# A change to a kernel

A Trainium2 kernel in Tile for eight cores. Each change is traced through the code before it is run; then its result is given, and at the end why.

## The inputs

From the reference program:

~~~python
kernel_name = 'mk_macaron_d1_jaxref_r4_a535d3'
~~~

The reference program's inputs, by name, type and shape, before any split over the cores:

~~~text
L0_attn_x: bfloat16 [1, 4096, 256]
L0_attn_WQ: bfloat16 [16, 16, 256]
L0_attn_WK: bfloat16 [16, 16, 256]
L0_attn_WV: bfloat16 [16, 16, 256]
L0_attn_WO: bfloat16 [16, 256, 16]
L0_ffn_W_exp: bfloat16 [256, 1024]
L0_ffn_b_exp: bfloat16 [1024]
L0_ffn_up_weights: bfloat16 [10, 512, 2, 2]
L0_ffn_up_bias: bfloat16 [1024]
L0_ffn_down_weights: bfloat16 [10, 512, 2, 2]
L0_ffn_W_con: bfloat16 [1024, 256]
L0_ffn_b_con: bfloat16 [256]
L0_ffn_down_bias: bfloat16 [256]
~~~

## The kernel

This version passes the check below.

~~~python
import numpy as np
import ml_dtypes
from concourse import mybir
import concourse.bass as bass
BF = mybir.dt.bfloat16
F32 = mybir.dt.float32
AF = mybir.ActivationFunctionType
ALU = mybir.AluOpType
GROUP = [list(range(8))]
ALL8 = ("core_a", "core_b", "hbm")
EPS = 1e-5
def input_shard_spec():
    return {
        "L0_ffn_W_exp": (None, ALL8),
        "L0_ffn_b_exp": (ALL8,),
        "L0_ffn_up_bias": (ALL8,),
    }
def _bf(a):
    return np.ascontiguousarray(a).astype(ml_dtypes.bfloat16)
def _tables():
    p = np.arange(64)
    i = np.arange(128)
    rep = np.zeros((64, 14, 128), np.float32)
    for k in range(7):
        for ik in range(2):
            rep[:, 2 * k + ik, :] = ((p[:, None] >> k) == (i[None, :] >> (k + 1))) & (((i[None, :] >> k) & 1) == ik)
    msk = np.zeros((64, 128), np.float32)
    off = 0
    for k in range(7):
        s = 1 << k
        msk[:, off:off + s] = (p[:, None] & (s - 1)) == np.arange(s)[None, :]
        off += s
    fold = np.concatenate([rep.reshape(64, -1), msk], axis=1)
    ident = np.eye(128, dtype=np.float32)
    hmask = ((i[:, None] // 16) == np.arange(8)[None, :]).astype(np.float32)
    gen = np.concatenate([ident, hmask], axis=1)
    r = np.arange(128)
    causal = np.zeros((8, 128, 16), np.float32)
    sel = np.zeros((8, 128, 8), np.float32)
    for c in range(8):
        causal[c] = r[:, None] <= (16 * c + np.arange(16))[None, :]
        sel[c, :, c] = 1.0
    core = np.concatenate([causal, sel], axis=2)
    e16 = np.zeros((16, 8, 128), np.float32)
    for b in range(8):
        e16[b, b, :] = 1.0
        e16[8 + b, b, :] = 1.0
    return _bf(fold), _bf(gen), _bf(core), _bf(e16.reshape(16, 1024))
def _zero_fill(eng, ap):
    eng.memset(ap, 0.0)
def kernel(tc, ins, outs):
    nc = tc.nc
    v, s, g, pe = nc.vector, nc.scalar, nc.gpsimd, nc.tensor
    ET = mybir.EngineType
    x = ins["L0_attn_x"]
    out = outs[0]
    t_fold, t_gen, t_core, t_e16 = _tables()
    d_fold = nc.inline_tensor(t_fold, name="c_fold")
    d_gen = nc.inline_tensor(t_gen, name="c_gen")
    d_core = nc.inline_tensor(t_core, name="c_core")
    d_e16 = nc.inline_tensor(t_e16, name="c_esel")
    pid = nc.partition_id()
    with (
        tc.sbuf_pool(name="w", bufs=1) as wp,
        tc.sbuf_pool(name="a", bufs=2) as ap,
        tc.psum_pool(name="ps", bufs=2) as pp,
    ):
        def big():
            return pp.tile([128, 1536], F32, name="psS", tag="S", bufs=2)
        def misc(dt=F32, tag="m"):
            return pp.tile([128, 512 if dt == F32 else 1024], dt, name="psM", tag=tag, bufs=1)
        def bcast(dst, src, pat="R p f -> S p R f", **kw):
            return (dst, src, pat, kw)
        def gather(*items):
            with tc.collective(replica_groups=GROUP, shared_outs=[d[:] for d, _, _, _ in items], sems=len(items)) as cc:
                incs = [cc.remote_dma_broadcast_einops(d[:], sr, remote_sem=r, repeat=pat, **kw)
                        for r, (d, sr, pat, kw) in zip(cc.sems, items)]
                for r, inc, (d, _, _, _) in zip(cc.sems, incs, items):
                    cc.wait_inc(r, inc, acquire=[d[:]])
        wlo = wp.tile([64, 2, 7, 4], BF, name="wlo")
        for ud, nm in enumerate(("up", "down")):
            srcv = ins[f"L0_ffn_{nm}_weights"][0:7].rearrange("k (c p) a b -> c p k (a b)", c=8)
            nc.sync.dma_start(out=wlo[:, ud, :, :], in_=srcv[bass.ds(pid, 1)].rearrange("o p k e -> (o p) k e"))
        fold = wp.tile([64, 15 * 128], BF, name="fold")
        s.dma_start(out=fold[:], in_=d_fold[:, :])
        gen = wp.tile([128, 136], BF, name="gen")
        g.dma_start(out=gen[:], in_=d_gen[:, :])
        ident = gen[:, 0:128]
        hmask = gen[:, 128:136]
        wexp = wp.tile([128, 2, 128], BF, name="wexp")
        s.dma_start(out=wexp[:], in_=ins["L0_ffn_W_exp"][:, :].rearrange("(h p) i -> p h i", p=128))
        wexpT = wp.tile([128, 258], BF, name="wexpT")
        g.dma_start(out=wexpT[:, 256:257], in_=ins["L0_ffn_b_exp"][:].unsqueeze(1))
        whi = wp.tile([128, 2, 12, 4], BF, name="whi")
        for ud, nm in enumerate(("up", "down")):
            srcv = ins[f"L0_ffn_{nm}_weights"][7:10].rearrange("k (n p) a b -> p (k n) (a b)", p=128)
            g.dma_start(out=whi[:, ud, :, :], in_=srcv)
        core = wp.tile([128, 24], BF, name="core")
        nc.sync.dma_start(out=core[:], in_=d_core[bass.ds(pid, 1)].rearrange("o p f -> (o p) f"))
        causal = core[:, 0:16]
        sel = core[:, 16:24]
        xt = wp.tile([128, 4, 256], BF, name="xt")
        xv = x[0].rearrange("(i t c u) d -> i t c u d", i=4, t=8, c=8, u=16)
        for i in range(4):
            nc.sync.dma_start(out=xt[:, i, :], in_=xv[i, :, bass.ds(pid, 1), :, :])
        wcon = wp.tile([128, 8, 256], BF, name="wcon", tag="r0")
        g.dma_start(out=wcon[:], in_=ins["L0_ffn_W_con"][:, :].rearrange("(b p) n -> p b n", p=128))
        ub = wp.tile([128, 1], BF, name="ub")
        g.dma_start(out=ub[:], in_=ins["L0_ffn_up_bias"][:].unsqueeze(1))
        wqkv = wp.tile([128, 3, 2, 256], BF, name="wqkv")
        for j, nm in enumerate(("WQ", "WK", "WV")):
            nc.sync.dma_start(out=wqkv[:, j, :, :], in_=ins[f"L0_attn_{nm}"].rearrange("h k d -> (h k) d").rearrange("(m p) d -> p m d", p=128))
        brow = wp.tile([2, 256], BF, name="brow")
        nc.sync.dma_start(out=brow[0:1, :], in_=ins["L0_ffn_b_con"][:].unsqueeze(0))
        nc.sync.dma_start(out=brow[1:2, :], in_=ins["L0_ffn_down_bias"][:].unsqueeze(0))
        esel = wp.tile([16, 1024], BF, name="esel")
        nc.sync.dma_start(out=esel[:], in_=d_e16[:, :])
        won = wp.tile([128, 2, 16, 16], BF, name="won")
        for m in range(2):
            nc.sync.dma_start(out=won[:, m, :, :], in_=ins["L0_attn_WO"][:, 128 * m:128 * (m + 1), :].rearrange("h p v -> p h v"))
        wup = wp.tile([128, 8, 260], BF, name="wup")
        wdn = wp.tile([128, 8, 256], BF, name="wdn")
        bias16 = wp.tile([16, 128], BF, name="bias16")
        ones2 = wp.tile([2, 128], BF, name="ones2")
        expo = wp.tile([128, 4], F32, name="expo")
        hmf = wp.tile([128, 8], F32, name="hmf")
        wT = wp.tile([128, 3, 2, 256], BF, name="wT")
        woT = wp.tile([128, 2, 256], BF, name="woT")
        pdg = [wp.tile([128, 16, 128], BF, name=f"pdg{t}") for t in range(8)]
        x1 = [wp.tile([128, 256], F32, name=f"x1_{i}") for i in range(4)]
        x2 = [wp.tile([128, 256], F32, name=f"x2_{i}") for i in range(4)]
        qm = [wp.tile([128, 2, 8, 128], BF, name=f"qm{i}") for i in range(4)]
        kraw = [wp.tile([128, 8, 256], BF, name=f"kraw{i}") for i in range(4)]
        kall = [wp.tile([128, 2, 8, 128], BF, name=f"kall{i}") for i in range(4)]
        vall = [wp.tile([128, 8, 272], BF, name=f"vall{i}") for i in range(4)]
        xnT1 = [wp.tile([128, 2, 128], BF, name=f"xnT1_{i}") for i in range(4)]
        gT1 = [wp.tile([128, 8, 128], BF, name=f"gT1_{i}") for i in range(4)]
        vl = [wp.tile([128, 16, 17], BF, name=f"vl{i}") for i in range(2)]
        def stats(src, mv):
            st = ap.tile([128, 6], F32, name="st", tag="st")
            v.bn_stats(st[:], src)
            v.bn_aggr(mv, st[:])
        def rstd_of(var, n):
            rs = ap.tile([128, n], F32, name="rs", tag="rs")
            ve = ap.tile([128, n], F32, name="ve", tag="ve")
            v.tensor_scalar(ve[:], var, EPS, None, op0=ALU.add)
            g.tensor_tensor(rs[:], ve[:], expo[:, 0:n], op=ALU.pow)
            return rs
        def norm(src, mean, rs):
            xn = ap.tile([128, 256], BF, name="xn", tag="xn")
            v.tensor_scalar(xn[:], src, mean, rs, op0=ALU.subtract, op1=ALU.mult)
            return xn
        def transp(xn, p):
            for h in range(2):
                pe.transpose(p[:, 128 * h:128 * (h + 1)], xn[:, 128 * h:128 * (h + 1)], ident)
        def two(p):
            return p[:, 0:256].rearrange("p (a b) -> p a b", a=2)
        def up_bank(xnT, ph, q, b0, b1):
            for b in range(b0, b1):
                for h in range(2):
                    pe.matmul(ph[:, 128 * b:128 * (b + 1)], lhsT=wup[:, 4 * q + b, 128 * h:128 * (h + 1)], rhs=xnT[:, h, :],
                              start=(b == 0 and h == 0), stop=False, skip_group_check=True)
            if b1 == 4:
                pe.matmul(ph[:, 0:512], lhsT=bias16[:], rhs=esel[:, 512 * q:512 * (q + 1)], start=False, stop=True, skip_group_check=True)
        def down(gT, py, b0=0, b1=8):
            if b0 == 0:
                pe.matmul(py, lhsT=ones2[:], rhs=brow[:], start=True, stop=False)
            for b in range(b0, b1):
                pe.matmul(py, lhsT=gT[:, b, :], rhs=wdn[:, b, :], start=False, stop=(b == 7))
        wsrc = wp.tile([128, 128], BF, name="wsrc")
        def warm(ps, n):
            for _ in range(n):
                pe.matmul(ps[:, 1024:1152], lhsT=wsrc[:], rhs=wsrc[:], start=True, stop=True, skip_group_check=True)
        with tc.manual_schedule(engines={ET.PE, ET.Activation, ET.DVE, ET.Pool}):
            v.memset(wsrc[:], 1.0)
            idle = big()
            warm(idle, 30)
            s.preload_act_table(AF.Gelu)
            v.memset(ones2[:], 1.0)
            v.memset(expo[:], -0.5)
            for k in range(2):
                v.memset(vl[k][:, :, 16:17], 1.0)
            yT = wp.tile([128, 258], BF, name="yT")
            v.memset(yT[:, 257:258], 0.0)
            wul = wp.tile([128, 260], BF, name="wul")
            v.memset(wul[:, 258:260], 0.0)
            v.tensor_copy(hmf[:], hmask)
            pt = misc(BF)
            for h in range(2):
                pe.transpose(pt[:, 128 * h:128 * (h + 1)], wexp[:, h, :], ident)
            s.copy(wexpT[:, 0:256], pt[:, 0:256])
            mlo = [wp.tile([128, 128], BF, name=f"mlo{u}") for u in range(2)]
            mch = [wp.tile([128, 128], F32, name=f"mch{u}") for u in range(2)]
            mbase = 15 * 128 - 128
            def lowmat(u, fps):
                off = 0
                offs = []
                for k in range(7):
                    S = 1 << k
                    xk = wp.tile([64, S, 4], BF, name=f"xk{u}{k}")
                    v.tensor_tensor(xk[:], fold[:, mbase + S - 1:mbase + 2 * S - 1].unsqueeze(2).broadcast_to([64, S, 4]),
                                    wlo[:, u, k, :].unsqueeze(1).broadcast_to([64, S, 4]), op=ALU.mult)
                    xf = xk[:].rearrange("p b (e i) -> p (b e) i", i=2)
                    for ik in range(2):
                        pe.matmul(fps[:, off:off + 2 * S], lhsT=fold[:, (2 * k + ik) * 128:(2 * k + ik + 1) * 128],
                                  rhs=xf[:, :, ik], start=(ik == 0), stop=(ik == 1))
                    if k < 5:
                        warm(idle, 1)
                    offs.append(off)
                    off += 2 * S
                cur, nxt = mch
                v.tensor_copy(cur[:, 0:2], fps[:, 0:2])
                for k in range(1, 7):
                    S = 1 << k
                    f = fps[:, offs[k]:offs[k] + 2 * S].rearrange("p (l e) -> p e l", e=2)
                    dst = (mlo[u] if k == 6 else nxt)[:, 0:2 * S].rearrange("p (e l) -> p e l", e=2)
                    v.tensor_tensor(dst, f, cur[:, 0:S].unsqueeze(1).broadcast_to([128, 2, S]), op=ALU.mult)
                    cur, nxt = nxt, cur
            lowmat(0, misc(tag="acc"))
            warm(idle, 24)
            h7 = whi[:, :, 0:4, :].rearrange("p u n (e i) -> p u n e i", e=2)
            h8 = whi[:, :, 4:8, :].rearrange("p u n (e i) -> p u n e i", e=2)
            h9 = whi[:, :, 8:12, :].rearrange("p u n (e i) -> p u n e i", e=2)
            chi = wp.tile([128, 2, 8, 8], F32, name="chi")
            c78 = wp.tile([128, 2, 8, 4], F32, name="c78")
            def chipath(u):
                for i9 in range(2):
                    for i8 in range(2):
                        c0 = 2 * i8 + 4 * i9
                        o = c78[:, u, c0:c0 + 2, :].rearrange("p i (b a) -> p i b a", b=2)
                        w7 = h7[:, u, i8 + 2 * i9, :, :].rearrange("p a i -> p i a").unsqueeze(2).broadcast_to([128, 2, 2, 2])
                        w8 = h8[:, u, 2 * i9:2 * i9 + 2, :, i8].rearrange("p a b -> p b a").unsqueeze(1).broadcast_to([128, 2, 2, 2])
                        g.tensor_tensor(o, w7, w8, op=ALU.mult)
                for i9 in range(2):
                    for j9 in range(2):
                        o = chi[:, u, 4 * i9:4 * i9 + 4, 4 * j9:4 * j9 + 4]
                        w9 = h9[:, u, :, j9, i9].unsqueeze(1).broadcast_to([128, 4, 4])
                        g.tensor_tensor(o, c78[:, u, 4 * i9:4 * i9 + 4, :], w9, op=ALU.mult)
            tmpc = wp.tile([128, 2, 8, 8], F32, name="tmpc")
            cown = wp.tile([128, 2, 8], F32, name="cown")
            selu = sel.unsqueeze(1).broadcast_to([128, 8, 8])
            def own(u):
                src = chi[:, u, :, :] if u == 0 else chi[:, u, :, :].rearrange("p a b -> p b a")
                v.tensor_tensor(tmpc[:, u, :, :], src, selu, op=ALU.mult)
                v.tensor_reduce(cown[:, u, :], tmpc[:, u, :, :], axis=mybir.AxisListType.X, op=ALU.add)
            chipath(0)
            for t in range(1, 5):
                _zero_fill(g, pdg[t][:, :, 0:16 * t])
            py = misc()
            pe.matmul(py[:, 0:257], lhsT=mlo[0][:], rhs=wexpT[:, 0:257], start=True, stop=True)
            warm(idle, 16)
            v.tensor_copy(yT[:, 0:257], py[:, 0:257])
            yall = wp.tile([128, 8, 258], BF, name="yall", tag="r1")
            gather(bcast(yall, yT[:]))
            own(0)
            diag = wp.tile([128, 8, 128], BF, name="diag")
            for c in range(8):
                s.activation(diag[:, c, :], ident, AF.Copy, scale=cown[:, 0, c:c + 1])
            chipath(1)
            _zero_fill(g, pdg[5][:, :, 0:80])
            lowmat(1, misc(tag="acc"))
            warm(idle, 36)
            own(1)
            mv1 = wp.tile([128, 4, 2], F32, name="mv1")
            stats(xt[:, 0, :], mv1[:, 0, :])
            rs0 = rstd_of(mv1[:, 0, 1:2], 1)
            pu = misc(tag="acc")
            pbi = misc()
            for c in range(8):
                pe.matmul(pbi[:, 0:1], lhsT=diag[:, c, :], rhs=yall[:, c, 256:257], start=(c == 0), stop=(c == 7))
            for h in range(2):
                for c in range(8):
                    pe.matmul(pu[:, 128 * h:128 * (h + 1)], lhsT=yall[:, c, 128 * h:128 * (h + 1)], rhs=diag[:, c, :], start=(c == 0), stop=(c == 7))
            bsum = wp.tile([128, 1], F32, name="bsum")
            v.tensor_tensor(bsum[:], pbi[:, 0:1], ub[:], op=ALU.add)
            v.tensor_copy(wul[:, 256:257], bsum[:])
            v.tensor_tensor(wul[:, 257:258], bsum[:], wul[:, 256:257], op=ALU.subtract)
            s.copy(wul[:, 0:256], pu[:, 0:256])
            gather(bcast(wup, wul[:]))
            pd = misc(BF)
            pe.transpose(pd[:, 0:128], mlo[1][:], ident)
            mdT = wp.tile([128, 128], BF, name="mdT")
            v.tensor_copy(mdT[:], pd[:, 0:128])
            warm(idle, 14)
            mdl = wp.tile([128, 8, 128], BF, name="mdl")
            for c in range(8):
                if c % 2:
                    s.activation(mdl[:, c, :], mdT[:], AF.Copy, scale=cown[:, 1, c:c + 1])
                else:
                    v.tensor_scalar(mdl[:, c, :], mdT[:], cown[:, 1, c:c + 1], None, op0=ALU.mult)
            xn = norm(xt[:, 0, :], mv1[:, 0, 0:1], rs0[:, 0:1])
            pw = misc(tag="acc")
            for c in range(8):
                pe.matmul(pw[:, 0:256], lhsT=mdl[:, c, :], rhs=wcon[:, c, :], start=(c == 0), stop=(c == 7))
            wdl = wp.tile([128, 256], BF, name="wdl")
            s.copy(wdl[:], pw[:, 0:256])
            gather(bcast(wdn, wdl[:]))
            p = misc(BF)
            transp(xn, p)
            v.tensor_copy(xnT1[0][:], two(p))
            bcol = wp.tile([128, 2, 8], BF, name="bcol")
            v.tensor_copy(bcol[:], wup[:, :, 256:258].rearrange("p b e -> p e b"))
            for i in range(1, 4):
                stats(xt[:, i, :], mv1[:, i, :])
            rs1 = rstd_of(mv1[:, 1:4, 1], 3)
            for t in range(6, 8):
                _zero_fill(g, pdg[t][:, :, 0:16 * t])
            for j in (1, 2, 0):
                pq = misc(BF, tag=("m", "acc")[j % 2])
                for dh in range(2):
                    for m in range(2):
                        pe.transpose(pq[:, 256 * dh + 128 * m:256 * dh + 128 * (m + 1)], wqkv[:, j, m, 128 * dh:128 * (dh + 1)], ident)
                s.copy(wT[:, j, :, :], pq[:, 0:512].rearrange("p (a b) -> p a b", a=2))
            def up_gelu(i):
                ph = big()
                for q in range(2):
                    up_bank(xnT1[i], ph[:, 512 * q:512 * (q + 1)], q, 0, 4)
                    yield
                s.activation(gT1[i][:], ph[:, 0:1024].rearrange("p (a b) -> p a b", a=8), AF.Gelu)
                yield
            pb = misc(BF)
            pe.transpose(pb[0:16, 0:128], bcol[:].rearrange("p e b -> p (e b)"), ident)
            v.tensor_copy(bias16[:], pb[0:16, 0:128])
            ug = [up_gelu(i) for i in range(4)]
            for _ in range(3):
                next(ug[0])
            for i in range(1, 4):
                xn = norm(xt[:, i, :], mv1[:, i, 0:1], rs1[:, i - 1:i])
                p = misc(BF, tag=("m", "acc")[i % 2])
                transp(xn, p)
                v.tensor_copy(xnT1[i][:], two(p))
            def qkv(i, tags=("m", "m")):
                py = misc(tag=tags[0])
                down(gT1[i], py[:, 0:256], 0, 4)
                yield
                down(gT1[i], py[:, 0:256], 4, 8)
                v.scalar_tensor_tensor(x1[i][:], py[:, 0:256], 0.5, xt[:, i, :], op0=ALU.mult, op1=ALU.add)
                mv = ap.tile([128, 2], F32, name="mv", tag="mv")
                stats(x1[i][:], mv[:])
                rs = rstd_of(mv[:, 1:2], 1)
                xn = norm(x1[i][:], mv[:, 0:1], rs[:, 0:1])
                yield
                yield
                yield
                p = misc(BF, tag=tags[1])
                transp(xn, p)
                xnT = ap.tile([128, 2, 128], BF, name="xnT2", tag="xnT2")
                v.tensor_copy(xnT[:], two(p))
                yield
                kl = ap.tile([128, 256], BF, name="kl", tag="kl")
                pk = misc(tag=tags[0])
                for m in range(2):
                    for h in range(2):
                        pe.matmul(pk[:, 128 * m:128 * (m + 1)], lhsT=wT[:, 1, h, 128 * m:128 * (m + 1)], rhs=xnT[:, h, :], start=(h == 0), stop=(h == 1))
                v.tensor_copy(kl[:], pk[:, 0:256])
                yield
                pv = misc(tag=tags[1])
                for h in range(2):
                    pe.matmul(pv[:, 0:256], lhsT=xnT[:, h, :], rhs=wT[:, 2, h, :], start=(h == 0), stop=(h == 1))
                vli = vl[i % 2]
                (s.copy if i < 2 else v.tensor_copy)(vli[:, :, 0:16], pv[:, 0:256].rearrange("p (a b) -> p a b", a=16))
                gather(bcast(kraw[i], kl[:]),
                       bcast(vall[i], vli[:].rearrange("p a b -> p (a b)"), "R (t u) f -> S (R u) t f", sizes=dict(t=8, u=16)))
                yield
                pq = misc(tag=tags[0])
                for m in range(2):
                    for h in range(2):
                        pe.matmul(pq[:, 128 * m:128 * (m + 1)], lhsT=wT[:, 0, h, 128 * m:128 * (m + 1)], rhs=xnT[:, h, :], start=(h == 0), stop=(h == 1))
                ql = ap.tile([128, 2, 128], BF, name="ql", tag="ql")
                v.tensor_copy(ql[:], two(pq))
                for h in range(8):
                    v.tensor_scalar(qm[i][:, :, h, :], ql[:], hmf[:, h:h + 1], None, op0=ALU.mult)
                yield
            def place_k(i):
                for m in range(2):
                    v.tensor_copy(kall[i][:, m, :, :].rearrange("p t (r u) -> p t r u", r=8),
                                  kraw[i][:, :, 128 * m:128 * (m + 1)].rearrange("p r (t u) -> p t r u", t=8))
            def run(gen_, n=99):
                for _ in range(n):
                    if next(gen_, 0) == 0:
                        break
            q0 = qkv(0, ("m", "acc"))
            q1 = qkv(1, ("m", "acc"))
            next(ug[1])
            run(q0, 2)
            run(ug[1])
            run(ug[2])
            run(q0, 2)
            run(q0, 1)
            run(q0, 1)
            run(q1, 2)
            run(q0)
            run(ug[3])
            run(q1, 3)
            s.preload_act_table(AF.Exp)
            run(q1)
            pq = misc(BF)
            for hh in range(2):
                for m in range(2):
                    pe.transpose(pq[:, 256 * hh + 128 * m:256 * hh + 128 * (m + 1)], won[:, m, 8 * hh:8 * (hh + 1), :].rearrange("p a b -> p (a b)"), ident)
            v.tensor_copy(woT[:], pq[:, 0:512].rearrange("p (a b) -> p a b", a=2))
        def units_of(i):
            quads = [(T, qd) for T in range(8 * i) for qd in range(4)]
            full = [("f", i, quads[k:k + 3]) for k in range(0, len(quads), 3)]
            dg = []
            for tt in range(8):
                if 128 - 16 * tt > 64:
                    dg += [("d", i, tt, 0), ("d", i, tt, 1)]
                else:
                    dg += [("d", i, tt, 2)]
            if not full:
                return dg
            res = []
            k = 0
            for a, f in enumerate(full):
                res.append(f)
                want = (a + 1) * len(dg) // len(full)
                res += dg[k:want]
                k = want
            return res
        units = [u for i in range(4) for u in units_of(i)]
        last_of = {}
        first_of = {}
        for a, u in enumerate(units):
            last_of[u[1]] = a
            first_of.setdefault(u[1], a)
        def score(u):
            ps = big()
            i = u[1]
            if u[0] == "f":
                for b, (T, qd) in enumerate(u[2]):
                    m, j = qd // 2, qd % 2
                    pe.matmul(ps[:, 512 * b:512 * (b + 1)], lhsT=kall[T // 8][:, m, T % 8, :], rhs=qm[i][:, m, 4 * j:4 * j + 4, :], start=True, stop=True)
            else:
                tt, mm = u[2], u[3]
                lo = 16 * tt
                n = 128 - lo
                for j in range(2):
                    if mm < 2:
                        pe.matmul(ps[:, 512 * j:512 * j + 4 * n], lhsT=kall[i][:, mm, tt, :], rhs=qm[i][:, mm, 4 * j:4 * j + 4, lo:128], start=True, stop=True)
                    else:
                        pe.matmul(ps[:, 512 * j:512 * j + 8 * n], lhsT=kall[i][:, j, tt, :], rhs=qm[i][:, j, :, lo:128], start=True, stop=True)
            return ps
        def expo_of(u, ps):
            i = u[1]
            if u[0] == "f":
                nb = len(u[2])
                pt = ap.tile([128, 12, 128], BF, name="pt", tag="pt", bufs=4)
                s.activation(pt[:, 0:4 * nb, :], ps[:, 0:512 * nb].rearrange("p (a b) -> p a b", b=128), AF.Exp, scale=0.25)
                return [(T, 4 * qd + a, pt[:, 4 * b + a, :]) for b, (T, qd) in enumerate(u[2]) for a in range(4)]
            tt, mm = u[2], u[3]
            lo = 16 * tt
            n = 128 - lo
            pd = pdg[tt]
            h0, nh = (8 * mm, 8) if mm < 2 else (0, 16)
            src = ps[:, 0:1024].rearrange("p (j f) -> p j f", j=2)[:, :, 0:nh // 2 * n].rearrange("p j (a b) -> p j a b", b=n)
            s.activation(pd[:, h0:h0 + nh, lo:128].rearrange("p (j a) b -> p j a b", j=2), src, AF.Exp, scale=0.25)
            v.tensor_tensor(pd[:, h0:h0 + nh, lo:lo + 16], pd[:, h0:h0 + nh, lo:lo + 16], causal.unsqueeze(1).broadcast_to([128, nh, 16]), op=ALU.mult)
            return [(8 * i + tt, h, pd[:, h, :]) for h in range(h0, h0 + nh)]
        accs = {}
        def weigh(a, items):
            i = units[a][1]
            st = a == first_of[i]
            if st:
                accs[i] = misc(tag="acc")
            for k, (T, h, p) in enumerate(items):
                pe.matmul(accs[i][:, 17 * h:17 * h + 17], lhsT=p, rhs=vall[T // 8][:, T % 8, 17 * h:17 * h + 17],
                          start=(st and k == 0), stop=(a == last_of[i] and k == len(items) - 1), skip_group_check=True)
        def normalize(i):
            accv = accs[i][:, 0:272].rearrange("p (a b) -> p a b", a=16)
            rec = ap.tile([128, 16], F32, name="rec", tag="rec")
            v.reciprocal(rec[:], accv[:, :, 16])
            at = ap.tile([128, 16, 16], BF, name="at", tag="at")
            v.tensor_tensor(at[:], accv[:, :, 0:16], rec[:].unsqueeze(2).broadcast_to([128, 16, 16]), op=ALU.mult)
            return at
        hpre = [wp.tile([128, 1024], F32, name=f"hpre{i}", tag=f"r{i}") for i in range(3)]
        xnT3 = [wp.tile([128, 2, 128], BF, name=f"xnT3_{i}") for i in range(4)]
        def post(i, at):
            p = misc(BF)
            transp(at[:].rearrange("p a b -> p (a b)"), p)
            aT = ap.tile([128, 2, 128], BF, name="aT", tag="aT")
            v.tensor_copy(aT[:], two(p))
            yield
            po = misc()
            for h in range(2):
                pe.matmul(po[:, 0:256], lhsT=aT[:, h, :], rhs=woT[:, h, :], start=(h == 0), stop=(h == 1))
            v.tensor_tensor(x2[i][:], po[:, 0:256], x1[i][:], op=ALU.add)
            mv = ap.tile([128, 2], F32, name="mv", tag="mv")
            stats(x2[i][:], mv[:])
            rs = rstd_of(mv[:, 1:2], 1)
            xn = norm(x2[i][:], mv[:, 0:1], rs[:, 0:1])
            yield
            yield
            yield
            p = misc(BF)
            transp(xn, p)
            v.tensor_copy(xnT3[i][:], two(p))
            yield
            if i < 3:
                for q in range(2):
                    ph = misc()
                    up_bank(xnT3[i], ph[:, :], q, 0, 2)
                    yield
                    up_bank(xnT3[i], ph[:, :], q, 2, 4)
                    v.tensor_copy(hpre[i][:, 512 * q:512 * (q + 1)], ph[:, :])
                    yield
        def emit(i, gt, tag="m"):
            py = misc(tag=tag)
            down(gt, py[:, 0:256])
            xo = ap.tile([128, 256], BF, name="xo", tag="xo", bufs=4)
            v.scalar_tensor_tensor(xo[:], py[:, 0:256], 0.5, x2[i][:], op0=ALU.mult, op1=ALU.add)
            og = wp.tile([128, 8, 256], BF, name=f"og{i}")
            gather(bcast(og, xo[:], "R (t u) f -> S (R u) t f", sizes=dict(t=8, u=16)))
            nc.sync.dma_start(out=out[0, 1024 * i:1024 * (i + 1), :].rearrange("(t q) d -> q t d", t=8), in_=og[:])
        with tc.manual_schedule(engines={ET.PE, ET.Activation}):
            fill = [qkv(2), qkv(3)]
            pending = {}
            sc = {}
            placed = set()
            def ensure(u):
                if u[1] not in placed:
                    placed.add(u[1])
                    place_k(u[1])
            for a in range(2):
                ensure(units[a])
                sc[a] = score(units[a])
            prev = None
            for a, u in enumerate(units):
                items = expo_of(u, sc.pop(a))
                if a + 2 < len(units):
                    ensure(units[a + 2])
                    sc[a + 2] = score(units[a + 2])
                if prev is not None:
                    weigh(a - 1, prev)
                    if a - 1 == last_of[units[a - 1][1]]:
                        i = units[a - 1][1]
                        fill.append(post(i, normalize(i)))
                prev = items
                if fill:
                    if next(fill[0], 0) == 0:
                        fill.pop(0)
            assert not fill
            weigh(len(units) - 1, prev)
            gts = []
            for i in range(3):
                gt = gT1[i]
                s.activation(gt[:], hpre[i][:].rearrange("p (a b) -> p a b", a=8), AF.Gelu)
                gts.append(gt)
            p3 = post(3, normalize(3))
            next(p3)
            emit(0, gts[0], "acc")
            next(p3)
            emit(1, gts[1], "acc")
            next(p3)
            next(p3)
            next(p3)
            ph = big()
            for q in range(2):
                up_bank(xnT3[3], ph[:, 512 * q:512 * (q + 1)], q, 0, 4)
            gt = gT1[3]
            s.activation(gt[:], ph[:, 0:1024].rearrange("p (a b) -> p a b", a=8), AF.Gelu)
            emit(2, gts[2], "acc")
            emit(3, gt)
~~~

## The check

Each version is built for the chip and then run in the instruction-level simulator with its race detector on. The run must end, and the outputs must be finite and agree with the reference within bounds. A version can fail by a data race, a semaphore race, a deadlock, NaN or inf, wrong values, a read of memory that it has not written, or a refusal by the build. The simulator fills memory that was never written with NaN and refuses most reads of bytes that still belong to an earlier tile. Tile gives a tile its slot at its first write; tiles of one tag take their slots in the order in which the code first writes them, while other ready work may be reordered; a deadlock over slots is found when the kernel is built.

## Change 1, to the kernel above

~~~diff
--- before.py
+++ after.py
@@ -192,7 +192,7 @@
             mlo = [wp.tile([128, 128], BF, name=f"mlo{u}") for u in range(2)]
             mch = [wp.tile([128, 128], F32, name=f"mch{u}") for u in range(2)]
             mbase = 15 * 128 - 128
-            def lowmat(u, fps):
+            def lowmat(u, fps, between=None):
                 off = 0
                 offs = []
                 for k in range(7):
@@ -208,6 +208,8 @@
                         warm(idle, 1)
                     offs.append(off)
                     off += 2 * S
+                if between:
+                    between()
                 cur, nxt = mch
                 v.tensor_copy(cur[:, 0:2], fps[:, 0:2])
                 for k in range(1, 7):
@@ -249,6 +251,8 @@
             py = misc()
             pe.matmul(py[:, 0:257], lhsT=mlo[0][:], rhs=wexpT[:, 0:257], start=True, stop=True)
             warm(idle, 16)
+            mv1 = wp.tile([128, 4, 2], F32, name="mv1")
+            stats(xt[:, 0, :], mv1[:, 0, :])
             v.tensor_copy(yT[:, 0:257], py[:, 0:257])
             yall = wp.tile([128, 8, 258], BF, name="yall", tag="r1")
             gather(bcast(yall, yT[:]))
@@ -258,12 +262,11 @@
                 s.activation(diag[:, c, :], ident, AF.Copy, scale=cown[:, 0, c:c + 1])
             chipath(1)
             _zero_fill(g, pdg[5][:, :, 0:80])
-            lowmat(1, misc(tag="acc"))
+            lowmat(1, misc(tag="acc"), lambda: (stats(xt[:, 1, :], mv1[:, 1, :]), stats(xt[:, 2, :], mv1[:, 2, :])))
             warm(idle, 36)
             own(1)
-            mv1 = wp.tile([128, 4, 2], F32, name="mv1")
-            stats(xt[:, 0, :], mv1[:, 0, :])
-            rs0 = rstd_of(mv1[:, 0, 1:2], 1)
+            stats(xt[:, 3, :], mv1[:, 3, :])
+            rs1 = rstd_of(mv1[:, :, 1], 4)
             pu = misc(tag="acc")
             pbi = misc()
             for c in range(8):
@@ -277,40 +280,48 @@
             v.tensor_tensor(wul[:, 257:258], bsum[:], wul[:, 256:257], op=ALU.subtract)
             s.copy(wul[:, 0:256], pu[:, 0:256])
             gather(bcast(wup, wul[:]))
+            xn1 = [norm(xt[:, i, :], mv1[:, i, 0:1], rs1[:, i:i + 1]) for i in range(2)]
             pd = misc(BF)
             pe.transpose(pd[:, 0:128], mlo[1][:], ident)
             mdT = wp.tile([128, 128], BF, name="mdT")
             v.tensor_copy(mdT[:], pd[:, 0:128])
-            warm(idle, 14)
+            pln = misc(BF)
+            for i in range(2):
+                for h in range(2):
+                    pe.transpose(pln[:, 256 * i + 128 * h:256 * i + 128 * (h + 1)], xn1[i][:, 128 * h:128 * (h + 1)], ident)
+            warm(idle, 8)
             mdl = wp.tile([128, 8, 128], BF, name="mdl")
             for c in range(8):
                 if c % 2:
                     s.activation(mdl[:, c, :], mdT[:], AF.Copy, scale=cown[:, 1, c:c + 1])
                 else:
                     v.tensor_scalar(mdl[:, c, :], mdT[:], cown[:, 1, c:c + 1], None, op0=ALU.mult)
-            xn = norm(xt[:, 0, :], mv1[:, 0, 0:1], rs0[:, 0:1])
             pw = misc(tag="acc")
             for c in range(8):
                 pe.matmul(pw[:, 0:256], lhsT=mdl[:, c, :], rhs=wcon[:, c, :], start=(c == 0), stop=(c == 7))
             wdl = wp.tile([128, 256], BF, name="wdl")
             s.copy(wdl[:], pw[:, 0:256])
             gather(bcast(wdn, wdl[:]))
-            p = misc(BF)
-            transp(xn, p)
-            v.tensor_copy(xnT1[0][:], two(p))
+            for i in range(2):
+                v.tensor_copy(xnT1[i][:], pln[:, 256 * i:256 * (i + 1)].rearrange("p (a b) -> p a b", a=2))
+            xn1 = [norm(xt[:, i, :], mv1[:, i, 0:1], rs1[:, i:i + 1]) for i in range(2, 4)]
+            pln = misc(BF, tag="acc")
+            for i in range(2):
+                for h in range(2):
+                    pe.transpose(pln[:, 256 * i + 128 * h:256 * i + 128 * (h + 1)], xn1[i][:, 128 * h:128 * (h + 1)], ident)
             bcol = wp.tile([128, 2, 8], BF, name="bcol")
             v.tensor_copy(bcol[:], wup[:, :, 256:258].rearrange("p b e -> p e b"))
-            for i in range(1, 4):
-                stats(xt[:, i, :], mv1[:, i, :])
-            rs1 = rstd_of(mv1[:, 1:4, 1], 3)
             for t in range(6, 8):
                 _zero_fill(g, pdg[t][:, :, 0:16 * t])
-            for j in (1, 2, 0):
-                pq = misc(BF, tag=("m", "acc")[j % 2])
+            def wtrans(j, tag):
+                pq = misc(BF, tag=tag)
                 for dh in range(2):
                     for m in range(2):
                         pe.transpose(pq[:, 256 * dh + 128 * m:256 * dh + 128 * (m + 1)], wqkv[:, j, m, 128 * dh:128 * (dh + 1)], ident)
                 s.copy(wT[:, j, :, :], pq[:, 0:512].rearrange("p (a b) -> p a b", a=2))
+            wtrans(1, "m")
+            for i in range(2):
+                v.tensor_copy(xnT1[2 + i][:], pln[:, 256 * i:256 * (i + 1)].rearrange("p (a b) -> p a b", a=2))
             def up_gelu(i):
                 ph = big()
                 for q in range(2):
@@ -324,11 +335,8 @@
             ug = [up_gelu(i) for i in range(4)]
             for _ in range(3):
                 next(ug[0])
-            for i in range(1, 4):
-                xn = norm(xt[:, i, :], mv1[:, i, 0:1], rs1[:, i - 1:i])
-                p = misc(BF, tag=("m", "acc")[i % 2])
-                transp(xn, p)
-                v.tensor_copy(xnT1[i][:], two(p))
+            wtrans(2, "acc")
+            wtrans(0, "m")
             def qkv(i, tags=("m", "m")):
                 py = misc(tag=tags[0])
                 down(gT1[i], py[:, 0:256], 0, 4)
@@ -380,25 +388,24 @@
                     if next(gen_, 0) == 0:
                         break
             q0 = qkv(0, ("m", "acc"))
-            q1 = qkv(1, ("m", "acc"))
+            q1 = qkv(1)
             next(ug[1])
             run(q0, 2)
             run(ug[1])
             run(ug[2])
             run(q0, 2)
-            run(q0, 1)
-            run(q0, 1)
-            run(q1, 2)
+            run(q0, 3)
+            run(ug[3])
+            s.preload_act_table(AF.Exp)
             run(q0)
-            run(ug[3])
-            run(q1, 3)
-            s.preload_act_table(AF.Exp)
-            run(q1)
+            place_k(0)
+        def wo_rows():
             pq = misc(BF)
             for hh in range(2):
                 for m in range(2):
                     pe.transpose(pq[:, 256 * hh + 128 * m:256 * hh + 128 * (m + 1)], won[:, m, 8 * hh:8 * (hh + 1), :].rearrange("p a b -> p (a b)"), ident)
             v.tensor_copy(woT[:], pq[:, 0:512].rearrange("p (a b) -> p a b", a=2))
+            yield
         def units_of(i):
             quads = [(T, qd) for T in range(8 * i) for qd in range(4)]
             full = [("f", i, quads[k:k + 3]) for k in range(0, len(quads), 3)]
@@ -513,10 +520,10 @@
             gather(bcast(og, xo[:], "R (t u) f -> S (R u) t f", sizes=dict(t=8, u=16)))
             nc.sync.dma_start(out=out[0, 1024 * i:1024 * (i + 1), :].rearrange("(t q) d -> q t d", t=8), in_=og[:])
         with tc.manual_schedule(engines={ET.PE, ET.Activation}):
-            fill = [qkv(2), qkv(3)]
-            pending = {}
+            fill = [q1, qkv(2), qkv(3), wo_rows()]
+            run(q1, 2)
             sc = {}
-            placed = set()
+            placed = {0}
             def ensure(u):
                 if u[1] not in placed:
                     placed.add(u[1])
@@ -536,8 +543,8 @@
                         i = units[a - 1][1]
                         fill.append(post(i, normalize(i)))
                 prev = items
-                if fill:
-                    if next(fill[0], 0) == 0:
+                for _ in range(2 if u[1] == 0 else 1):
+                    if fill and next(fill[0], 0) == 0:
                         fill.pop(0)
             assert not fill
             weigh(len(units) - 1, prev)
~~~

### Trace

1. Hunks in order.
 - `lowmat` gains `between`, called after its matmuls and before `v.tensor_copy(cur...)`.
 - `mv1` and the stats of block 0 move ahead of the `yT` copy.
 - Stats of blocks 1 and 2 go into `lowmat(1)`, and block 3 follows `own(1)`. A single `rs1` of width 4 replaces `rs0` and the old `rs1`.
 - Norms and transposes are paired: `pln` on tag m, then `pln` on tag acc. Warm drops from 14 to 8.
 - `wtrans(j, tag)` is split: 1 on m, then 2 on acc and 0 on m after `ug[0]`.
 - `q1 = qkv(1)` now uses (m, m). Its run moves into the second block. `ug[3]`, the Exp preload and `place_k(0)` are reordered.
 - The WO transposes become the generator `wo_rows`. `fill` becomes `[q1, qkv(2), qkv(3), wo_rows()]`, `placed = {0}`, and there are two fill steps per unit while `u[1] == 0`.

2. Names and operands of the statistics. Does anything read `mv1` before it is written? Column 0 is written before the `yT` copy, 1 and 2 by the lambda, and 3 after `own(1)`. `rstd_of(mv1[:, :, 1], 4)` comes after all four. `expo` is `[128, 4]`, so `expo[:, 0:4]` is exactly in range, and its memset is early. The pow is a GpSimd operation on SBUF tiles only. `rs0` has no remaining reader. The lambda captures `mv1`, which is bound before the call.

3. The callback inside `lowmat(1)`. Could it hold up the acc slot in a cycle? VectorE runs stats(1) and stats(2), which need only `xt` and tag `st` (two slots, each freed by its `bn_aggr`), and then the `fps` reads. No TensorE work is awaited there, so `fps` is merely released a little later. The wait closes on the `xt` DMAs, which stand at the top of the SP queue with no dependence on compute.

4. SBUF slots of `xn` (two). Norms 0 and 1 fill both. Norms 2 and 3 need the transposes into the first `pln` to have finished.
 - TensorE order: `pd` transpose, four `pln` transposes, warm, `pw`, the second `pln`.
 - VectorE order: norms 0 and 1, `mdT`, even `mdl`, copies to `xnT1[0..1]`, norms 2 and 3.

 The first transposes wait only on norms 0 and 1. Norm 2 waits only on those transposes. The chain runs forward. `rs` has two slots: `rs1` takes one, `qkv(0)` takes the other, and `qkv(1)` reuses the first long after norm 3.

5. PSUM tag m, one bank, in first-write order: `pbi` (freed by `bsum`), `pd` (freed by the `mdT` copy), first `pln` (freed by the two `xnT1` copies), `wtrans(1)` (freed by a ScalarE copy), `pb` (freed by `bias16`), `wtrans(0)`, then `py` of q0. Does a reader depend on the next holder? The `xnT1[0..1]` copies stand before `wtrans(1)` in code, and `pb` waits on a ScalarE copy queued behind `wdl`, which needs only `pw`. No.

6. PSUM tag acc: `fps`, `pu`, `pw`, second `pln`, `wtrans(2)`, then q0's acc tiles. The second `pln` waits for `s.copy(wdl...)`. Its readers are the copies to `xnT1[2 + i]`, behind `bcol`, which waits for the `wup` gather. That gather was issued from `wul`, produced before any of this. `wtrans(2)` waits for those copies; meanwhile `ug[0]` needs only `xnT1[0]`, `wup` and `bias16`. VectorE reaches `bias16` after the `xnT1[2..3]` copies, and its `pb` transpose precedes `ug[0]` on TensorE. No loop.

7. Width and flags of `pln`. A BF tile is 1024 elements, 2 KiB, one bank. Highest column is 256·1 + 128·2 = 512, in range. The Trainium skill says a 2-byte transpose never accumulates and overwrites, so cleared bits cost nothing; runs of 128 are even and aligned. The `(a b)` views read 256 columns that the transposes wrote.

8. q0 in block one. The generator yields eight times: half down, norm, two empty yields, transpose, kl, pv with gather, pq. The calls run 2, 2, 3, then the rest: yields 1–4, 5–7, and 8. `ug[3]` finishes its Gelu before the Exp preload. `kraw[0]`'s gather is issued at yield 7, ahead of `place_k(0)`, so that last VectorE entry reads bytes already requested; nothing in block one sits behind it.

9. q1 in block two. `run(q1, 2)` takes yields 1 and 2. Its `py` on m is closed by the `scalar_tensor_tensor`. The old acc tag would collide with `accs[0]`; with (m, m) it does not. First iterations: a=0 gives yields 3 and 4; a=1 gives 5 and 6; a=2 gives 7 (`s.copy` of pv, gathers) and 8 (`qm[1]`); a=3 exhausts it. The `pv` copy on ScalarE waits for TensorE work queued behind `score(4)` and `weigh(1)`, which need exp(2) and exp(1), both earlier on ScalarE. Forward again.

10. When is block 1 first needed? `units_of(0)` gives tt 0–3 two units each and tt 4–7 one, 12 in all. `score(units[12])` is emitted at a=10 after `ensure`, which calls `place_k(1)`. By then 20 steps have run, so q1's `kraw[1]`, `vall[1]` and `qm[1]` writes are all traced earlier. The dependencies are tracked tile by tile.

11. `wo_rows` against `post(0)`. Steps needed: 7 for q1, 9 and 9 for the others, 2 for `wo_rows`, 27. Iterations 0–11 give 24. `post(0)` is appended at a=12 behind `wo_rows`, so `woT` is written at step 26 before `post(0)`'s second step reads it. No m tile spans a yield except `py` and `ph`, and within those spans nothing else takes m, because generators run one at a time from `fill[0]`.

12. End of the loop. Units are 12 + 23 + 34 + 44 = 113. `post(2)` is appended at a=69 and needs 10 steps, so `assert not fill` holds. `place_k(2)` at a=33 and `place_k(3)` at a=67 follow the qkv generators, done by a=14. `vl[1]` is rewritten by `qkv(3)` only after q1's gather read, a tracked hazard. `kl` alternates over two slots, a later write waiting on the send.

13. Weighing. No slot cycle, unwritten read or illegal operand was found. Collective internals are not printed; the set of gathers and their order are the same on all cores. The riskiest new access is `score(units[12])` reading `qm[1]` from the q1 that was moved, closed by `fill = [q1, ...]` with two steps per unit, which finishes q1 at a=3. The forecast is that the version passes.

Verdict before the run: it passes the check (chance of passing: 87 in 100).

### Result

The version passed the check.

## Why change 1 passed

A near version deadlocked:

~~~text
concourse.bass_interp.DeadlockException: Deadlock detected!
Tile psM_787 (needed by I-788, InstMatmult from kernel.py::155) is waiting for a slot of tag 'acc' of pool 'ps' (bufs=1); all of that tag's slots are held by psM_778.
If the tiles on a line above must be live at the same time, raise bufs= for their tag or give some of them another tag.
Core 0, ins I-789, InstMatmult from kernel.py::155 deadlocked waiting for instruction I-788, InstMatmult from kernel.py::155 to start in instruction I-789
Core 0, ins I-791, InstTensorCopy from kernel.py::356 deadlocked waiting for instruction I-788, InstMatmult from kernel.py::155 to complete in instruction I-791
[cut]
~~~

From that version to this one:

~~~diff
--- before.py
+++ after.py
@@ -389,5 +389,5 @@
                         break
             q0 = qkv(0, ("m", "acc"))
-            q1 = qkv(1, ("m", "acc"))
+            q1 = qkv(1)
             next(ug[1])
             run(q0, 2)
~~~

This change moves all of `q1` into the second block, where its steps interleave with attention units. The easiest break is tag `acc`, which has one slot. At a=1, `weigh(0)` takes it for `accs[0]`, and `normalize(0)`, traced at a=12 after `weigh(11)`, is its last reader. The fill steps of a=0 are `q1`'s two empty yields; those of a=1 are its transposes and `kl`. `q1 = qkv(1)` keeps the default `("m", "m")`, so both land in `m`, and each of these two tiles is read out within its own step.

The near version differs only in `q1 = qkv(1, ("m", "acc"))`. There the transposes of a=1 ask for `acc` while `accs[0]` holds it. TensorE runs in manual order, so the remaining weighs queue behind those transposes and the slot is never freed. The message fits: psM_787 waits for the `acc` slot held by psM_778. The eight numbers between them, 779 to 786, match the eight matmuls of `weigh(0)`, so psM_778 is `accs[0]`; I-788 and I-789, both from the line of `pe.transpose` in `transp`, are the two transposes, and I-791 is the `xnT` copy.

The rule, one slot per `acc` held until its last reader, comes from `bufs=1` in the code and from the message. In the earlier passing kernel `q1` finished in the first block, before `accs[0]` existed; `("m", "acc")` was safe there.

On a chip. No chip run of this version is shown, and a pass in the simulator leaves that open.

The trace in hindsight. The forecast was right. Step 9 decided it: "The old acc tag would collide with `accs[0]`; with (m, m) it does not", which the near version's deadlock bears out, though the step did not run the cycle through. Step 13 ranked `score(units[12])` as riskiest instead; that read was covered by a=3, as counted. Step 3 is false in "at the top of the SP queue": two `wlo` loads and the `core` load precede the four `xt` loads; its conclusion stands. Step 4 is false in "wait only on norms 0 and 1": the first `pln` also waits for the one `m` slot, which `pd` holds until the `mdT` copy. Step 6 is false in "needs only": `ug[0]` also reads `esel`. Neither closes a loop, since the `mdT` copy stands right behind those norms on VectorE and `esel` is a plain load. The counts of 8 yields, 27 fill steps, 12 + 23 + 34 + 44 = 113 units, and a=10, 33, 67 and 69 recount correctly. Step 13 left collective internals open; the pass settles them for the simulator only.

To carry over. When a generator is moved to interleave with a long accumulation, check every PSUM tag it takes against the tag the accumulator holds; with one slot and TensorE in manual order, sharing it between the accumulator's first and last matmul deadlocks.
